# A change to a kernel

A Trainium2 kernel in raw Bass. Each change is traced through the code before it is run; then its result is given, and at the end why.

## The inputs

From the reference program:

~~~python
kernel_name = 'mk_perceiver_d1_seqx_r4_b5b664'
~~~

The reference program's inputs, by name, type and shape:

~~~text
x: float32 [64, 64, 256]
ctx_768: float32 [64, 256, 192]
L0_xattn_Wq: float32 [256, 512]
L0_xattn_Wk: float32 [192, 512]
L0_xattn_Wv: float32 [192, 512]
L0_xattn_Wo: float32 [512, 256]
L0_xattn_bo: float32 [256]
L0_attn_Wq: float32 [256, 256]
L0_attn_bq: float32 [256]
L0_attn_Wk: float32 [256, 256]
L0_attn_bk: float32 [256]
L0_attn_Wv: float32 [256, 256]
L0_attn_bv: float32 [256]
L0_attn_Wo: float32 [256, 256]
L0_attn_bo: float32 [256]
L0_attn_rw: float32 [16, 16, 64]
L0_ffn_router_w: float32 [256, 8]
L0_ffn_w_in: float32 [8, 256, 256]
L0_ffn_b_in: float32 [8, 256]
L0_ffn_w_out: float32 [8, 256, 256]
L0_ffn_b_out: float32 [8, 256]
~~~

## The kernel

This version passes the check below. Parts that the changes do not touch are left out, as marked.

~~~python
from contextlib import ExitStack
import concourse.bass as bass
from concourse import mybir
F32 = mybir.dt.float32
F32R = mybir.dt.float32r
U32 = mybir.dt.uint32
ALU = mybir.AluOpType
ACT = mybir.ActivationFunctionType
AX = mybir.AxisListType
P = 128
BANK = 512
LN_EPS = 1e-5
PHI_EPS = 1e-6
def after(engine, semaphore, value):
    if isinstance(value, int) and value <= 0:
        return
    engine.wait_ge(semaphore, value)
# ... lines 18 to 20 left out
def slot(tiles, t):
    return tiles[:, bass.ds(t, 1), :]
def linear_attention_weights(nc, stack, D, H, F):
    KD = D // P
    w = {}
    for name, cols in (("wq", D), ("wk", D), ("wv", D), ("wo", D), ("rw", H // KD * F)):
# ... lines 27 to 29 left out
    w["bias_raw"] = stack.enter_context(nc.sbuf_tensor("la_bias_raw", [P, 2, D], F32))
    w["bias_rows"] = stack.enter_context(nc.sbuf_tensor("la_bias_rows", [P, 2, D], F32R))
# ... lines 32 to 39 left out
def linear_attention_loads(sp, raw, w, Wq, bq, Wk, bk, Wv, bv, Wo, bo, rw):
    H, DK, F = rw.shape
    KD = Wq.shape[0] // P
    def matrices():
        for n, src in enumerate((Wq, Wk, Wv, Wo)):
            sp.dma_start(la_raw(raw, n, w), src.rearrange("(k p) n -> p k n", p=P)).then_inc(w["here"], 16)
    def biases():
        for i, b in enumerate((bq, bk)):
            sp.dma_start(w["bias_cols"][:, i, :], b.rearrange("(k p) -> p k", p=P), allow_slow_non_contiguous=True
                         ).then_inc(w["here"], 16)
        for i, b in enumerate((bv, bo)):
            for row in (0, 32):
                sp.dma_start(w["bias_raw"][row:row + 1, i, :], b.rearrange("(a n) -> a n", a=1)).then_inc(w["here"], 16)
    def features(k):
        sp.wait_ge(w["rw_zeroed"], 1)
        for i in range(H // KD):
            sp.dma_start(la_raw(raw, 4, w)[i * DK:(i + 1) * DK, k, i * F:(i + 1) * F], rw[k * (H // KD) + i, :, :]
                         ).then_inc(w["here"], 16)
    return [matrices, biases] + [lambda k=k: features(k) for k in range(KD)]
# ... lines 59 to 80 left out
def cross_attention(nc, x, ctx_in, Wq, Wk, Wv, Wo, bo, xres, ident, next_weights, next_inputs):
    NB, NQ, D = x.shape
# ... lines 83 to 87 left out
    NT = NB // TB
    UT = 2
    NU = NT // UT
    UTOK = UT * P
# ... lines 92 to 94 left out
    KD = D // P
# ... lines 96 to 99 left out
    with ExitStack() as stack:
        def sb(name, shape, dt=F32):
            return stack.enter_context(nc.sbuf_tensor(name, shape, dt))
        def sem(name):
            return stack.enter_context(nc.semaphore(name))
# ... lines 105 to 111 left out
        wo_hi = sb("wo_hi", [P, HP, D], F32R)
        wo_lo = sb("wo_lo", [P, HP, D], F32R)
        bo_raw = sb("bo_raw", [P, D])
        bo_rows = sb("bo_rows", [P, D], F32R)
# ... lines 116 to 129 left out
        xn = sb("xa_xn", [P, UT, D])
# ... lines 131 to 199 left out
        def _(sp):
            def load_ctx(t, buf):
                src = ctx_tiles[bass.ds(t, 1), :, :, :].rearrange("a p m d -> p (a m) d")
                sp.dma_start(ctx_nat[buf][:, :, 0:DC], src).then_inc(ctx_here[buf], 16)
                sp.dma_start(ctx_nat[buf][:, :, DC:2 * P], src[:, :, P:DC]).then_inc(ctx_here[buf], 16)
            def load_x(u):
                sp.dma_start(xres[:, bass.ds(UT * u, UT), :], x_tiles[:, bass.ds(UT * u, UT), :]).then_inc(x_here, 16)
            load_x(0)
            load_ctx(0, 0)
            load_split_rows(sp, 0, Wk)
            sp.dma_start(raw[:, 2:4, :], Wq.rearrange("(k p) n -> p k n", p=P)).then_inc(w_in[1], 16)
            load_ctx(1, 1)
            sp.wait_ge(x_here, 16)
            load_x(1)
            def loads(u):
                for a in range(2):
                    sp.wait_ge(ctxT_done, 4 * u + 2 * a - 2)
                    load_ctx(UT * u + a, a)
            def unit(u):
                loads(u)
                sp.wait_ge(x_here, 16 * u + 16)
                load_x(u + 1)
            parts = linear_attention_loads(sp, raw_flat, next_weights, *next_inputs)
            for n, part in enumerate(parts):
                unit(n + 1)
                sp.wait_ge(w_hi_done, WEIGHTS)
                sp.wait_ge(w_lo_done, WEIGHTS - 1)
                part()
            with sp.Fori(len(parts) + 1, NU - 1) as u:
# ... lines 229 to 259 left out
        def _(act):
# ... lines 261 to 275 left out
            def q_of(u, g):
                act.wait_ge(q_full, 2 * u + g + 1)
                src = turn_ps[:, :].rearrange("p (c i) -> p c i", i=NQ)
                for h in range(2):
                    rows = slice(h * DH, (h + 1) * DH)
                    dst = q_hi[rows, 2 * g:2 * g + 2, :, h * NQ:(h + 1) * NQ].rearrange("p a c i -> p (a c) i")
                    nc.scalar.activation(dst, src[rows], ACT.Copy, scale=SCALE).then_inc(q_hi_done, 1)
# ... lines 283 to 290 left out
            def oT_of(t):
                for b in range(TB):
                    act.wait_ge(o_full, TB * t + b + 1)
                    for h in range(2):
                        rows = slice(h * DH, (h + 1) * DH)
# ... lines 296 to 323 left out
            def tile(u, a, last):
                t = UT * u + a
                nxt = (a + 1) % 2
                more = not (last and a == 1)
# ... lines 328 to 331 left out
                if not last and a == 1:
# ... lines 333 to 338 left out
                if not last and a == 1:
# ... lines 340 to 347 left out
                if not last and a == 1:
# ... lines 349 to 365 left out
        def _(dve):
            def moments_of(u):
                for a in range(UT):
                    dve.wait_ge(x_here, 16 * u + 16)
                    nc.vector.bn_stats(stats[:, a, :], slot(xres, UT * u + a)).then_inc(stats_done, 1)
# ... lines 371 to 374 left out
                nc.vector.tensor_scalar(var_eps[:, :, :], moments[:, :, 1:2], LN_EPS, None, ALU.add).then_inc(var_done, 1)
            def xn_of(u):
                dve.wait_ge(rstd_done, u + 1)
                for a in range(UT):
                    nc.vector.tensor_scalar(xn[:, a:a + 1, :], slot(xres, UT * u + a), moments[:, a, 0:1], rstd[:, a, :],
# ... lines 380 to 399 left out
            def q_of(u, g):
                src = turn_ps[:, :].rearrange("p (c i) -> p c i", i=NQ)
                for h in range(2):
                    rows = slice(h * DH, (h + 1) * DH)
# ... lines 404 to 419 left out
            def oT_of(t):
                for b in range(TB):
                    for h in range(2):
                        rows = slice(h * DH, (h + 1) * DH)
                        cols = slice(b * NQ, (b + 1) * NQ)
# ... lines 425 to 428 left out
            def x_of(t):
                dve.wait_ge(out_full, t + 1)
                dst = slot(xres, t)
                nc.vector.tensor_tensor(dst, turn_ps[:, 0:D].unsqueeze(1), dst, ALU.add).then_inc(x_done, 1)
# ... lines 433 to 464 left out
            def tile(u, a, last):
                t = UT * u + a
                nxt = (a + 1) % 2
                more = not (last and a == 1)
# ... lines 469 to 475 left out
                if not last and a == 1:
# ... lines 477 to 482 left out
                if not last and a == 1:
# ... lines 484 to 489 left out
                if not last and a == 1:
# ... lines 491 to 494 left out
                if not last and a == 0:
# ... lines 496 to 499 left out
                if not last and a == 0:
# ... lines 501 to 513 left out
        def _(pe):
# ... lines 515 to 518 left out
            def turn_ctx(u, buf):
                t = UT * u + buf
                pe.wait_ge(ctx_here[buf], 32 * u + 32)
                after(pe, v_odd_done, 2 * t)
# ... lines 523 to 532 left out
            def keys(t, hp):
                if hp == 0:
                    pe.wait_ge(ctxT_done, 2 * t + 2)
                if hp == 0:
                    after(pe, v_even_done, 2 * t)
                elif hp == 3:
                    pe.wait_ge(kT_done, HP * t + 1)
                products(proj_ps[:, KEY_BANK[hp], :], context_pairs(wk_hi, wk_lo, True, slice(hp * P, (hp + 1) * P))
                         ).then_inc(k_full, 1)
            def values(t, m):
# ... lines 543 to 546 left out
                products(proj_ps[:, VALUE_BANK[m], :], context_pairs(wv_hi, wv_lo, False, slice(m * P, (m + 1) * P))
                         ).then_inc(v_full, 1)
            def turn_xn(u):
                pe.wait_ge(xn_done, UT * u + UT)
                after(pe, x_done, UT * u - 1)
# ... lines 552 to 556 left out
            def queries(u, g):
# ... lines 558 to 561 left out
                for i in range(2):
                    cols = slice((2 * g + i) * P, (2 * g + i + 1) * P)
# ... lines 564 to 567 left out
            def scores(u, a, n):
# ... lines 569 to 572 left out
                if n < TB:
                    after(pe, oT_done, 2 * TB * (t - 1) + 2 * n + 2)
# ... lines 575 to 580 left out
            def turn_probs(t, g):
# ... lines 582 to 584 left out
                if g == 0:
                    after(pe, x_done, t)
# ... lines 587 to 606 left out
            def project_out(t):
                pe.wait_ge(oT_done, 2 * TB * t + 2 * TB)
                products(turn_ps[:, 0:D],
# ... lines 610 to 628 left out
            def tile(u, a, last):
                t = UT * u + a
                more = not (last and a == 1)
# ... lines 632 to 638 left out
                if not last and a == 1:
# ... lines 640 to 643 left out
                if not last and a == 1:
# ... lines 645 to 648 left out
                if not last and a == 1:
                    queries(u + 1, 1)
                for g in range(4):
                    if more:
                        values(t + 1, g)
                    if g == 0 and not last and a == 1:
# ... lines 655 to 666 left out
def mixture_weights(nc, stack, raw_stack, E, D, H):
    KD, KH = D // P, H // P
# ... lines 669 to 671 left out
    for part in ("hi", "lo"):
        sb("win_" + part, [P, E, KD, H], F32R)
        sb("wout_" + part, [P, E, KH, D], F32R)
# ... lines 675 to 677 left out
    sb("b_out_raw", [P, D])
    sb("b_out_rows", [P, D], F32R)
    sb("raw_in", [P, E, KD, H], until=raw_stack)
    sb("raw_out", [P, E, KH, D], until=raw_stack)
# ... lines 682 to 685 left out
def load_mixture(sp, w, router_w, w_in, b_in, w_out, b_out):
    E, KD = w_in.shape[0], w_in.shape[1] // P
    for e in range(E):
        sp.dma_start(w["raw_in"][:, e, :, :], w_in[e].rearrange("(k p) n -> p k n", p=P)).then_inc(w["here"], 16)
        sp.dma_start(w["raw_out"][:, e, :, :], w_out[e].rearrange("(k p) n -> p k n", p=P)).then_inc(w["here"], 16)
        sp.dma_start(w["b_in_cols"][:, e, :], b_in[e].rearrange("(k p) -> p k", p=P),
                     allow_slow_non_contiguous=True).then_inc(w["here"], 16)
    for k in range(KD):
        sp.dma_start(w["raw_router"][:, k, :], router_w[k * P:(k + 1) * P, :]).then_inc(w["here"], 16)
    sp.wait_ge(w["zeroed"], 1)
    for n in range(3):
        sp.dma_start(w["b_out_raw"][n * MOE_LANE:n * MOE_LANE + E, :], b_out).then_inc(w["here"], 16)
def split_expert_hi(nc, act, w, e):
    act.wait_ge(w["here"], w["HERE"])
    for part, raw in (("win_hi", "raw_in"), ("wout_hi", "raw_out")):
        nc.scalar.activation(w[part][:, bass.ds(e, 1), :, :].rearrange("p e k n -> p (e k n)"),
                             w[raw][:, bass.ds(e, 1), :, :].rearrange("p e k n -> p (e k n)"), ACT.Copy
                             ).then_inc(w["hi_done"], 1)
def split_expert_lo(nc, pool, w, e):
    for n, (hi, lo, raw) in enumerate((("win_hi", "win_lo", "raw_in"), ("wout_hi", "wout_lo", "raw_out"))):
        pool.wait_ge(w["hi_done"], 2 * e + n + 1)
        views = [w[name][:, bass.ds(e, 1), :, :].rearrange("p e k n -> p (e k n)") for name in (lo, raw, hi)]
        nc.gpsimd.tensor_tensor(views[0], views[1], views[2].bitcast(F32), ALU.subtract).then_inc(w["lo_done"], 1)
def split_small_hi(nc, act, w):
    E = w["raw_router"].shape[2]
# ... lines 711 to 713 left out
    nc.scalar.activation(w["b_out_rows"][:, :], w["b_out_raw"][:, :], ACT.Copy).then_inc(w["small_hi_done"], 1)
def split_small_lo(nc, dve, w):
    E = w["raw_router"].shape[2]
# ... lines 717 to 719 left out
    rows = slice(2 * MOE_LANE, 3 * MOE_LANE)
    nc.vector.tensor_tensor(w["b_out_rows"][rows, :], w["b_out_raw"][rows, :], w["b_out_rows"][rows, :].bitcast(F32),
                            ALU.subtract).then_inc(w["small_lo_done"], 1)
def linear_attention(nc, weights, D, H, DK, F, xres, ident, next_weights, next_inputs):
    NT = xres.shape[1]
    UT = 2
    NU = NT // UT
    UTOK = UT * P
    TB = 2
    ROWS = P // TB
    KD = D // P
# ... lines 731 to 735 left out
    with ExitStack() as stack:
        def sb(name, shape, dt=F32):
            return stack.enter_context(nc.sbuf_tensor("la_" + name, shape, dt))
        def sem(name):
            return stack.enter_context(nc.semaphore("la_" + name))
# ... lines 741 to 750 left out
        xn = sb("xn", [P, UT, D])
# ... lines 752 to 761 left out
        o_nat = sb("o_nat", [P, UT, D])
# ... lines 763 to 801 left out
        E = next_inputs[1].shape[0]
        assert E + 1 < NU - 1
        @block.sync
        def _(sp):
            load_mixture(sp, next_weights, *next_inputs)
        @block.gpsimd
        def _(pool):
# ... lines 809 to 820 left out
            for n, (dst, value) in enumerate(fills):
                after(pool, consts_done, n)
                nc.gpsimd.memset(dst, value).then_inc(consts_done, 1)
# ... lines 824 to 832 left out
        def _(act):
# ... lines 834 to 843 left out
            def v_of(u):
                act.wait_ge(v_full, u + 1)
                for a in range(UT):
                    for b in range(TB):
                        rows = slice(b * ROWS, (b + 1) * ROWS)
                        src = ends_ps[rows, a * D:(a + 1) * D].rearrange("p (c h d) -> p c h d", h=2, d=DK)
                        nc.scalar.activation(v_ones[rows, a, :, b, :, 0:DK], src, ACT.Copy).then_inc(v_done, 1)
            def kv_of(t, a):
                act.wait_ge(kv_full, t + 1)
                for h in range(2):
                    rows = slice(h * F, (h + 1) * F)
                    src = sum_ps[rows, :, 0:GP * PAIR].rearrange("p g (c n) -> p g c n", n=2 * DV)[:, :, :, h * DV:(h + 1) * DV]
                    dst = kv[rows, a, :, :, h, :].rearrange("p (g c) b d -> p g (c b) d", g=2)
                    nc.scalar.activation(dst, src, ACT.Copy).then_inc(kv_done, 1)
            def oT_of(t, a):
                act.wait_ge(o_turned, t + 1)
                nc.scalar.activation(oT_hi[:, a, :, :].rearrange("p k n -> p (k n)"), (turn_ps, q_ps)[a][:, 0:D],
# ... lines 861 to 866 left out
            def unit(u, first, last):
# ... lines 868 to 870 left out
                if not last:
                    xnT_of(u + 1)
                kv_of(UT * u + 1, 1)
                if not last:
# ... lines 875 to 877 left out
                if not last:
# ... lines 879 to 889 left out
        def _(dve):
            def moments_of(u):
                for a in range(UT):
                    nc.vector.bn_stats(stats[:, a, :], slot(xres, UT * u + a)).then_inc(stats_done, 1)
# ... lines 894 to 897 left out
                nc.vector.tensor_scalar(var_eps[:, :, :], moments[:, :, 1:2], LN_EPS, None, ALU.add).then_inc(var_done, 1)
            def xn_of(u):
                dve.wait_ge(rstd_done, u + 1)
                for a in range(UT):
                    nc.vector.tensor_scalar(xn[:, a:a + 1, :], slot(xres, UT * u + a), moments[:, a, 0:1], rstd[:, a, :],
# ... lines 903 to 908 left out
            def qk_of(u, i):
                dve.wait_ge(qk_hi_done[i], KD * u + KD)
                for k in range(KD):
                    nc.vector.scalar_tensor_tensor(out=qk_lo[i][:, k, :], in0=(q_ps, k_ps)[i][:, k * UTOK:(k + 1) * UTOK],
                                                   scalar=bias_cols[:, i, k:k + 1], in1=qk_hi[i][:, k, :].bitcast(F32),
                                                   op0=ALU.add, op1=ALU.subtract).then_inc(qk_done[i], 1)
            def feat_of(u, n, dst):
                dve.wait_ge(feat_full, FEATS * u + n + 1)
                nc.vector.tensor_scalar(dst, feat_ps[:, n % 2, :], 0.0, PHI_EPS, ALU.max, ALU.add).then_inc(feat_done, 1)
# ... lines 918 to 922 left out
            def divide(t, a):
                dve.wait_ge(num_full, t + 1)
                for b in range(TB):
                    rows = slice(b * ROWS, (b + 1) * ROWS)
                    src = sum_ps[rows, :, 0:GP * PAIR].rearrange("p g (c b h d) -> p g c b h d", b=TB, h=2, d=DV)
                    nc.vector.tensor_scalar(den[rows, a, :].rearrange("p (g c h) -> p g c h", g=2, h=2),
                                            src[:, :, :, b, :, DK], PHI_EPS, None, ALU.add).then_inc(den_done, 1)
# ... lines 930 to 932 left out
                for b in range(TB):
                    rows = slice(b * ROWS, (b + 1) * ROWS)
                    for g in range(2):
                        src = sum_ps[rows, g, 0:GP * PAIR].rearrange("p (c b h d) -> p c b h d", b=TB, h=2, d=DV)
                        inv = inv_den[rows, a, g * 2 * GP:(g + 1) * 2 * GP].rearrange("p (c h) -> p c h", h=2)
                        dst = o_nat[rows, a, g * P:(g + 1) * P].rearrange("p (c h d) -> p c h d", h=2, d=DK)
                        nc.vector.tensor_tensor(dst, src[:, :, b, :, 0:DK], inv.unsqueeze(3).to_broadcast([ROWS, GP, 2, DK]),
                                                ALU.mult).then_inc(o_done, 1)
            def oT_of(t, a):
                dve.wait_ge(oT_hi_done, t + 1)
                nc.vector.tensor_tensor(oT_lo[:, a, :, :].rearrange("p k n -> p (k n)"), (turn_ps, q_ps)[a][:, 0:D],
                                        oT_hi[:, a, :, :].rearrange("p k n -> p (k n)").bitcast(F32), ALU.subtract
                                        ).then_inc(oT_done, 1)
            def x_of(u):
                dve.wait_ge(out_full, u + 1)
                dst = xres[:, bass.ds(UT * u, UT), :]
                nc.vector.tensor_tensor(dst, ends_ps[:, :].rearrange("p (a n) -> p a n", a=UT), dst, ALU.add
# ... lines 950 to 956 left out
            def unit(u, first, last):
# ... lines 958 to 961 left out
                if not last:
# ... lines 963 to 968 left out
                if not last:
# ... lines 970 to 972 left out
                if not last:
                    qk_of(u + 1, 0)
                divide(UT * u, 0)
                if not last:
# ... lines 977 to 990 left out
        def _(pe):
# ... lines 992 to 997 left out
            def turn_xn(u):
                pe.wait_ge(xn_done, UT * u + UT)
                after(pe, oT_done, UT * (u - 1))
# ... lines 1001 to 1005 left out
            def project_qk(u, i):
                pe.wait_ge(xnT_done, u + 1)
                if i == 0:
                    after(pe, oT_done, UT * (u - 1))
                w_hi, w_lo = split[("wq", "wk")[i]]
                for m in range(KD):
                    cols = slice(m * P, (m + 1) * P)
# ... lines 1013 to 1016 left out
            def project_v(u):
                after(pe, x_done, u - 1)
                w_hi, w_lo = split["wv"]
                for a in range(UT):
                    tok = slice(a * P, (a + 1) * P)
                    ins = products(ends_ps[:, a * D:(a + 1) * D],
                                   [(ones_rows[:, :], bias_rows[:, 0, :])] +
                                   [pair for k in range(KD) for pair in
                                    three(xnT_hi[:, k, tok], xnT_lo[:, k, tok], w_hi[:, k, :], w_lo[:, k, :])])
                ins.then_inc(v_full, 1)
            def k_features(u, a):
                pe.wait_ge(qk_done[1], KD * u + KD)
                tok = slice(a * P, (a + 1) * P)
                for k in range(KD):
                    n = KD * a + k
                    after(pe, feat_done, FEATS * u + max(n - 1, 0))
                    products(feat_ps[:, n % 2, :], three(qk_hi[1][:, k, tok], qk_lo[1][:, k, tok],
                                                         rw_hi[:, k, :], rw_lo[:, k, :])).then_inc(feat_full, 1)
            def q_features(u, c):
# ... lines 1036 to 1039 left out
                for i in range(2):
                    k, pair = (2 * c + i) // GP, (2 * c + i) % GP
                    cols = slice(pair * P, (pair + 1) * P)
# ... lines 1043 to 1045 left out
            def sum_kv(u, a):
                t = UT * u + a
                if a == 0:
                    pe.wait_ge(v_done, UT * TB * u + UT * TB)
                    after(pe, o_done, 2 * TB * t)
# ... lines 1051 to 1058 left out
            def numerators(u, a):
# ... lines 1060 to 1065 left out
                tok = slice(a * P, (a + 1) * P)
                for c in range(HP):
                    out = sum_ps[:, c // GP, (c % GP) * PAIR:(c % GP + 1) * PAIR]
                    ins = nc.tensor.matmul(out, q_feat[:, c, tok],
# ... lines 1070 to 1079 left out
            def project_out(u, a, last_v):
                t = UT * u + a
                pe.wait_ge(oT_done, t + 1)
                if a == 0:
                    pe.wait_ge(v_done, last_v)
                w_hi, w_lo = split["wo"]
                ins = products(ends_ps[:, a * D:(a + 1) * D],
                         [(ones_rows[:, :], bias_rows[:, 1, :])] +
                         [pair for k in range(KD) for pair in
                          three(oT_hi[:, a, k, :], oT_lo[:, a, k, :], w_hi[:, k, :], w_lo[:, k, :])])
                if a == UT - 1:
                    ins.then_inc(out_full, 1)
            turn_xn(0)
            pe.wait_ge(weights["lo_done"], len(LA_PIECES) + 1)
            project_qk(0, 0)
            project_qk(0, 1)
            pe.wait_ge(consts_done, CONSTS)
            project_v(0)
            def unit(u, first, last):
                V_DONE = UT * TB * (u + 1)
                k_features(u, 0)
                if not first:
                    project_out(u - 1, 0, V_DONE)
                    turn_o(u - 1, 1, KD * u + KD)
                k_features(u, 1)
                sum_kv(u, 0)
                if not first:
                    project_out(u - 1, 1, V_DONE)
                q_features(u, 0)
                q_features(u, 1)
                if not last:
                    turn_xn(u + 1)
                sum_kv(u, 1)
                q_features(u, 2)
                q_features(u, 3)
                if not last:
                    project_qk(u + 1, 0)
                numerators(u, 0)
                if not last:
                    project_qk(u + 1, 1)
                    project_v(u + 1)
                turn_o(u, 0)
                numerators(u, 1)
            unit(0, True, False)
            with pe.Fori(1, NU - 1) as u:
                unit(u, False, False)
            unit(NU - 1, False, True)
            project_out(NU - 1, 0, UT * TB * NU)
            turn_o(NU - 1, 1, KD * NU)
            project_out(NU - 1, 1, UT * TB * NU)
def mixture(nc, weights, xres, ident, out):
    _, E, KD, H = weights["win_hi"].shape
    D = KD * P
    TOP = 2
    NT = xres.shape[1]
    UT = 4
    NU = NT // UT
# ... lines 1137 to 1143 stand in the diff
        def sb(name, shape, dt=F32):
            return stack.enter_context(nc.sbuf_tensor("moe_" + name, shape, dt))
        def sem(name):
            return stack.enter_context(nc.semaphore("moe_" + name))
        win_hi, win_lo, wout_hi, wout_lo = (weights[n] for n in ("win_hi", "win_lo", "wout_hi", "wout_lo"))
        router = weights["router"]
        b_in_cols, b_out_rows = weights["b_in_cols"], weights["b_out_rows"]
        expert_ids = sb("expert_ids", [P, UT, E])
        scratch = sb("scratch", [P, 1])
        stats = sb("stats", [P, UT, 6])
        moments = sb("moments", [P, UT, 2])
        var_eps = sb("var_eps", [P, UT, 1])
        rstd = sb("rstd", [P, UT, 1])
        minus_half = sb("minus_half", [P, UT, 1])
        xn = sb("xn", [P, UT, D])
        xnT_hi = [sb(f"xnT_hi{i}", [P, KD, UTOK], F32R) for i in range(2)]
        xnT_lo = [sb(f"xnT_lo{i}", [P, KD, UTOK], F32R) for i in range(2)]
        logitsT = sb("logitsT", [P, UTOK])
        part_sums = sb("part_sums", [P, UT, 2 * E])
        logit_sums = sb("logit_sums", [P, UT, E])
        neg_max = sb("neg_max", [P, UT, 1])
        shifted = sb("shifted", [P, UT, E])
        exps = sb("exps", [P, UT, E])
        exp_sum = sb("exp_sum", [P, UT, 1])
        inv_sum = sb("inv_sum", [P, UT, 1])
        probs = sb("probs", [P, UT, E])
        top_p = sb("top_p", [P, UT, 8])
        top_id = sb("top_id", [P, UT, 8], U32)
        top_idf = sb("top_idf", [P, UT, 8])
        is_first = sb("is_first", [P, UT, E])
        is_second = sb("is_second", [P, UT, E])
        chosen = sb("chosen", [P, UT, E])
        gates = [sb(f"gates{i}", [P, UT, E]) for i in range(2)]
        gate_parts = sb("gate_parts", [P, UT, P])
        gatesT = [sb(f"gatesT{i}", [P, UTOK], F32R) for i in range(2)]
        h = [sb(f"h{i}", [P, KH, UTOK]) for i in range(2)]
        h_hi = [sb(f"h_hi{i}", [P, KH, UTOK], F32R) for i in range(2)]
        h_lo = [sb(f"h_lo{i}", [P, KH, UTOK], F32R) for i in range(2)]
        h_ps = stack.enter_context(nc.psum_tensor("moe_h_ps", [P, 4, BANK], F32))
        y_ps = stack.enter_context(nc.psum_tensor("moe_y_ps", [P, 2, BANK], F32))
        aux_ps = stack.enter_context(nc.psum_tensor("moe_aux_ps", [P, 2, BANK], F32))
        zeroed = sem("zeroed")
        ids_done = sem("ids_done")
        consts_done = sem("consts_done")
        stats_done = sem("stats_done")
        moments_done = sem("moments_done")
        var_done = sem("var_done")
        rstd_done = sem("rstd_done")
        xn_done = sem("xn_done")
        xn_turned = sem("xn_turned")
        xnT_hi_done = sem("xnT_hi_done")
        xnT_done = sem("xnT_done")
        logits_full = sem("logits_full")
        logitsT_done = sem("logitsT_done")
        logits_turned = sem("logits_turned")
        shifted_done = sem("shifted_done")
        exps_done = sem("exps_done")
        route = sem("route")
        gates_turned = sem("gates_turned")
        gatesT_done = sem("gatesT_done")
        h_full = sem("h_full")
        gelu_done = sem("gelu_done")
        h_hi_done = sem("h_hi_done")
# ... lines 1207 to 1212 stand in the diff
        block = stack.enter_context(nc.Block())
# ... lines 1214 to 1220 stand in the diff
        def _(pool):
            nc.gpsimd.iota(expert_ids[:, :, :], pattern=[[0, UT], [1, E]], base=0, channel_multiplier=0,
                           allow_small_or_imprecise_dtypes=True).then_inc(ids_done, 1)
            pool.wait_ge(ids_done, 1)
            pool.wait_ge(consts_done, CONSTS)
            with pool.Fori(0, NU) as u:
                pool.wait_ge(var_done, u + 1)
                nc.gpsimd.tensor_tensor(rstd[:, :, :], var_eps[:, :, :], minus_half[:, :, :], ALU.pow
                                        ).then_inc(rstd_done, 1)
        @block.scalar
        def _(act):
            def xnT_of(u, u_parity):
                for k in range(KD):
                    act.wait_ge(xn_turned, KD * u + k + 1)
                    nc.scalar.activation(xnT_hi[u_parity][:, k, :], aux_ps[:, k, :], ACT.Copy).then_inc(xnT_hi_done, 1)
            def exps_of(u):
                act.wait_ge(shifted_done, u + 1)
                nc.scalar.activation(exps[:, :, :], shifted[:, :, :], ACT.Exp).then_inc(exps_done, 1)
            def logitsT_of(u):
                act.wait_ge(logits_full, u + 1)
                nc.scalar.activation(logitsT[0:2 * E, :], aux_ps[0:2 * E, 0, :], ACT.Copy).then_inc(logitsT_done, 1)
            def gatesT_of(u, u_parity):
                act.wait_ge(gates_turned, u + 1)
                nc.scalar.activation(gatesT[u_parity][:, :], aux_ps[:, 0, :], ACT.Copy).then_inc(gatesT_done, 1)
            def hidden_of(u, e):
                i = e % 2
                for m in range(KH):
                    act.wait_ge(h_full, KH * (E * u + e) + m + 1)
                    nc.scalar.activation(h[i][:, m, :], h_ps[:, 2 * i + m, :], ACT.Gelu_apprx_tanh,
                                         bias=b_in_cols[:, e, m:m + 1]).then_inc(gelu_done, 1)
                for m in range(KH):
                    act.wait_ge(gelu_done, KH * (E * u + e) + m + 1)
                    nc.scalar.activation(h_hi[i][:, m, :], h[i][:, m, :], ACT.Copy).then_inc(h_hi_done, 1)
            xnT_of(0, 0)
# ... lines 1255 to 1273 stand in the diff
                unit(2 * v, 0, False)
                unit(2 * v + 1, 1, False)
            unit(NU - 2, 0, False)
            unit(NU - 1, 1, True)
        @block.vector
        def _(dve):
            def moments_of(u):
                for a in range(UT):
                    nc.vector.bn_stats(stats[:, a, :], slot(xres, UT * u + a)).then_inc(stats_done, 1)
                settle(nc, stats_done, UT * u + UT, scratch[:, :])
                for a in range(UT):
                    nc.vector.bn_aggr(moments[:, a, :], stats[:, a, :]).then_inc(moments_done, 1)
                dve.wait_ge(moments_done, UT * u + UT)
                nc.vector.tensor_scalar(var_eps[:, :, :], moments[:, :, 1:2], LN_EPS, None, ALU.add).then_inc(var_done, 1)
            def xn_of(u):
                dve.wait_ge(rstd_done, u + 1)
                for a in range(UT):
                    nc.vector.tensor_scalar(xn[:, a:a + 1, :], slot(xres, UT * u + a), moments[:, a, 0:1], rstd[:, a, :],
                                            ALU.subtract, ALU.mult).then_inc(xn_done, 1)
            def xnT_of(u, u_parity):
                for k in range(KD):
                    dve.wait_ge(xnT_hi_done, KD * u + k + 1)
                    nc.vector.tensor_tensor(xnT_lo[u_parity][:, k, :], aux_ps[:, k, :], xnT_hi[u_parity][:, k, :].bitcast(F32), ALU.subtract
                                            ).then_inc(xnT_done, 1)
            def shift_of(u):
                dve.wait_ge(logits_turned, u + 1)
                nc.vector.tensor_copy(part_sums[:, :, :], aux_ps[:, 1, :].rearrange("p (a n) -> p a n", a=UT)[:, :, 0:2 * E]
                                      ).then_inc(route, 1)
                dve.wait_ge(route, ROUTE * u + 1)
                lg = logit_sums[:, :, :]
                nc.vector.tensor_tensor(lg, part_sums[:, :, 0:E], part_sums[:, :, E:2 * E], ALU.add).then_inc(route, 1)
                dve.wait_ge(route, ROUTE * u + 2)
                nc.vector.tensor_reduce(neg_max[:, :, :].rearrange("p a o -> p (a o)"), lg, AX.X, ALU.max, negate=True
                                        ).then_inc(route, 1)
                dve.wait_ge(route, ROUTE * u + 3)
                nc.vector.tensor_tensor(shifted[:, :, :], lg, neg_max[:, :, :].to_broadcast([P, UT, E]), ALU.add
                                        ).then_inc(shifted_done, 1)
            def gates_of(u, u_parity):
                step = ROUTE * u + 3
                dve.wait_ge(exps_done, u + 1)
                nc.vector.tensor_reduce(exp_sum[:, :, :].rearrange("p a o -> p (a o)"), exps[:, :, :], AX.X, ALU.add
                                        ).then_inc(route, 1)
                dve.wait_ge(route, step + 1)
                nc.vector.reciprocal(inv_sum[:, :, :], exp_sum[:, :, :]).then_inc(route, 1)
                dve.wait_ge(route, step + 2)
                nc.vector.tensor_tensor(probs[:, :, :], exps[:, :, :], inv_sum[:, :, :].to_broadcast([P, UT, E]), ALU.mult
                                        ).then_inc(route, 1)
                settle(nc, route, step + 3, scratch[:, :])
                for a in range(UT):
                    nc.vector.max(top_p[:, a, :], probs[:, a, :]).then_inc(route, 1)
                settle(nc, route, step + 3 + UT, scratch[:, :])
                for a in range(UT):
                    nc.vector.max_index(top_id[:, a, :], top_p[:, a, :], probs[:, a, :]).then_inc(route, 1)
                dve.wait_ge(route, step + 3 + 2 * UT)
                nc.vector.tensor_copy(top_idf[:, :, :], top_id[:, :, :]).then_inc(route, 1)
                dve.wait_ge(route, step + 4 + 2 * UT)
                for n, same in enumerate((is_first, is_second)):
                    nc.vector.tensor_tensor(same[:, :, :], expert_ids[:, :, :],
                                            top_idf[:, :, n:n + 1].to_broadcast([P, UT, E]), ALU.is_equal).then_inc(route, 1)
                dve.wait_ge(route, step + 6 + 2 * UT)
                nc.vector.tensor_tensor(chosen[:, :, :], is_first[:, :, :], is_second[:, :, :], ALU.add).then_inc(route, 1)
                dve.wait_ge(route, step + 7 + 2 * UT)
                nc.vector.tensor_tensor(gates[u_parity][:, :, :], probs[:, :, :], chosen[:, :, :], ALU.mult).then_inc(route, 1)
                dve.wait_ge(route, step + 8 + 2 * UT)
                for lane in (0, 2):
                    nc.vector.tensor_copy(gate_parts[:, :, lane * LANE:lane * LANE + E].bitcast(F32R), gates[u_parity][:, :, :]
                                          ).then_inc(route, 1)
                dve.wait_ge(route, step + 10 + 2 * UT)
                nc.vector.tensor_tensor(gate_parts[:, :, LANE:LANE + E], gates[u_parity][:, :, :], gate_parts[:, :, 0:E], ALU.subtract
                                        ).then_inc(route, 1)
            def hidden_of(u, e):
                i = e % 2
                for m in range(KH):
# ... lines 1347 to 1356 stand in the diff
                        ins = nc.vector.scalar_tensor_tensor(out=dst, in0=y_ps[:, j, i * D:(i + 1) * D].unsqueeze(1),
# ... lines 1358 to 1370 stand in the diff
            moments_of(0)
            xn_of(0)
            xnT_of(0, 0)
            shift_of(0)
            dve.wait_ge(ids_done, 1)
            dve.wait_ge(zeroed, 2)
            gates_of(0, 0)
# ... lines 1378 to 1390 stand in the diff
                            xnT_of(u + 1, 1 - i)
                        if e == 5:
# ... lines 1393 to 1399 stand in the diff
                unit(2 * v, 0, False)
                unit(2 * v + 1, 1, False)
            unit(NU - 2, 0, False)
            unit(NU - 1, 1, True)
        @block.tensor
        def _(pe):
            def products(out, pairs):
                for n, (w, m) in enumerate(pairs):
                    ins = nc.tensor.matmul(out, w, m, start=n == 0, stop=n == len(pairs) - 1)
                return ins
            def three(w_hi, w_lo, m_hi, m_lo):
                return [(w_hi, m_hi), (w_lo, m_hi), (w_hi, m_lo)]
# ... lines 1412 to 1419 stand in the diff
            def logits(u, i):
                pe.wait_ge(xnT_done, KD * u + KD)
                products(aux_ps[0:2 * E, 0, :],
                         [(router[:, k, :], part[i][:, k, :]) for k in range(KD) for part in (xnT_hi, xnT_lo)]
                         ).then_inc(logits_full, 1)
            def turn_logits(u):
                pe.wait_ge(logitsT_done, u + 1)
                for a in range(UT):
                    ins = nc.tensor.transpose(aux_ps[:, 1, a * P:(a + 1) * P], logitsT[:, a * P:(a + 1) * P], ident[:, :])
                ins.then_inc(logits_turned, 1)
            def turn_gates(u):
                pe.wait_ge(route, ROUTE * u + ROUTE)
                for a in range(UT):
                    ins = nc.tensor.transpose(aux_ps[:, 0, a * P:(a + 1) * P], gate_parts[:, a, :], ident[:, :])
                ins.then_inc(gates_turned, 1)
            def hidden(u, u_parity, e):
                i = e % 2
                if e == 0:
                    pe.wait_ge(xnT_done, KD * u + KD)
                for m in range(KH):
                    after(pe, gelu_done, KH * E * u + max(KH * (e - 2) + m + 1, 0))
                    cols = slice(m * P, (m + 1) * P)
                    products(h_ps[:, 2 * i + m, :],
                             [pair for k in range(KD) for pair in
# ... lines 1444 to 1469 stand in the diff
            pe.wait_ge(weights["lo_done"], 2 * E)
            logits(0, 0)
            turn_logits(0)
            hidden(0, 0, 0)
# ... lines 1474 to 1500 stand in the diff
                unit(2 * v, 0, False)
                unit(2 * v + 1, 1, False)
            unit(NU - 2, 0, False)
            unit(NU - 1, 1, True)
def perceiver_block(nc, x, ctx, xattn, attn, ffn, out):
    NT = x.shape[0] * x.shape[1] // P
    with ExitStack() as stack:
        xres = stack.enter_context(nc.sbuf_tensor("xres", [P, NT, x.shape[2]], F32))
        ident = stack.enter_context(nc.sbuf_tensor("ident", [P, P], F32))
        H, DK, F = attn[-1].shape
        weights = linear_attention_weights(nc, stack, x.shape[2], H, F)
        cross_attention(nc, x, ctx, *xattn, xres, ident, weights, attn)
        with ExitStack() as raw_stack:
            expert_weights = mixture_weights(nc, stack, raw_stack, *ffn[1].shape)
            linear_attention(nc, weights, x.shape[2], H, DK, F, xres, ident, expert_weights, ffn)
        mixture(nc, expert_weights, xres, ident, out)
_XATTN = ["L0_xattn_Wq", "L0_xattn_Wk", "L0_xattn_Wv", "L0_xattn_Wo", "L0_xattn_bo"]
_ATTN = ["L0_attn_Wq", "L0_attn_bq", "L0_attn_Wk", "L0_attn_bk", "L0_attn_Wv", "L0_attn_bv", "L0_attn_Wo", "L0_attn_bo",
         "L0_attn_rw"]
_FFN = ["L0_ffn_router_w", "L0_ffn_w_in", "L0_ffn_b_in", "L0_ffn_w_out", "L0_ffn_b_out"]
def kernel(**inputs):
    import numpy as _np
    import concourse.bacc as _bacc
    from concourse.bass_utils import run_bass_kernel_spmd as _run
    nc = _bacc.Bacc("TRN2", target_bir_lowering=False, num_devices=1)
    arrays, aps = {}, {}
    for name in ["x", "ctx_768"] + _XATTN + _ATTN + _FFN:
        a = _np.ascontiguousarray(inputs[name])
        arrays[f"in_{name}"] = a
        aps[name] = nc.dram_tensor(f"in_{name}", a.shape, mybir.dt.from_np(a.dtype), kind="ExternalInput").ap()
    out = nc.dram_tensor("out", inputs["x"].shape, F32, kind="ExternalOutput").ap()
    perceiver_block(nc, aps["x"], aps["ctx_768"], [aps[n] for n in _XATTN], [aps[n] for n in _ATTN],
                    [aps[n] for n in _FFN], out)
    return _run(nc, [arrays], core_ids=[0]).results[0]["out"]
~~~

## The check

Each version is built for the chip and then run in the instruction-level simulator with its race detector on. The run must end, and the outputs must be finite and agree with the reference within bounds. A version can fail by a data race, a semaphore race, a deadlock, NaN or inf, wrong values, a read of memory that it has not written, or a refusal by the build. The simulator fills memory that was never written with NaN and refuses most reads of bytes that still belong to an earlier tile.

## Change 1, to the kernel above

~~~diff
--- before.py
+++ after.py
@@ -1137,7 +1137,6 @@
     UTOK = UT * P
     KH = H // P
     LANE = MOE_LANE
-    USES = E + 1
     assert UTOK == BANK and 2 * D == BANK and TOP == 2
     out_tiles = out.rearrange("(t b) q d -> (b q) t d", b=P // out.shape[1])
     with ExitStack() as stack:
@@ -1207,6 +1206,8 @@
         h_done = sem("h_done")
         y_full = sem("y_full")
         y_done = sem("y_done")
+        biases_full = sem("biases_full")
+        biases_done = sem("biases_done")
         stored = sem("stored")
         CONSTS = 1
         ROUTE = 7 + 2 * UT + 7
@@ -1214,7 +1215,7 @@
         @block.sync
         def _(sp):
             with sp.Fori(0, NU) as u:
-                sp.wait_ge(y_done, 2 * USES * u + 2 * USES)
+                sp.wait_ge(y_done, 2 * E * u + 2 * E)
                 sp.dma_start(out_tiles[:, bass.ds(UT * u, UT), :], xres[:, bass.ds(UT * u, UT), :]).then_inc(stored, 16)
             sp.wait_ge(stored, 16 * NU)
         @block.gpsimd
@@ -1255,19 +1256,21 @@
             act.wait_ge(zeroed, 2)
             logitsT_of(0)
             exps_of(0)
+            hidden_of(0, 0)
             gatesT_of(0, 0)
             def unit(u, i, last):
-                for e in range(E):
+                for e in range(1, E):
                     hidden_of(u, e)
                     if not last:
-                        if e == 3:
+                        if e == 4:
                             xnT_of(u + 1, 1 - i)
-                        if e == 4:
+                        if e == 5:
                             logitsT_of(u + 1)
-                        if e == 5:
+                        if e == 6:
                             exps_of(u + 1)
-                        if e == 7:
-                            gatesT_of(u + 1, 1 - i)
+                if not last:
+                    hidden_of(u + 1, 0)
+                    gatesT_of(u + 1, 1 - i)
             unit(0, 0, False)
             unit(1, 1, False)
             with act.Fori(1, NU // 2 - 1) as v:
@@ -1347,10 +1350,12 @@
                     dve.wait_ge(h_hi_done, KH * (E * u + e) + m + 1)
                     nc.vector.tensor_tensor(h_lo[i][:, m, :], h[i][:, m, :], h_hi[i][:, m, :].bitcast(F32), ALU.subtract
                                             ).then_inc(h_done, 1)
-            def add_expert(u, u_parity, use, e):
+            def add_expert(u, u_parity, e):
+                if e == 2:
+                    dve.wait_ge(biases_done, u + 1)
                 for j in range(2):
-                    dve.wait_ge(y_full, 2 * (USES * u + use) + j + 1)
-                    after(dve, y_done, 2 * USES * u + max(2 * use + j - 1, 0))
+                    dve.wait_ge(y_full, 2 * (E * u + e) + j + 1)
+                    after(dve, y_done, 2 * E * u + 2 * e + j - 1)
                     for i in range(2):
                         a = 2 * j + i
                         dst = slot(xres, UT * u + a)
@@ -1358,13 +1363,12 @@
                                                              scalar=gates[u_parity][:, a, e:e + 1], in1=dst,
                                                              op0=ALU.mult, op1=ALU.add)
                     ins.then_inc(y_done, 1)
-            def add_biases(u, use):
-                for j in range(2):
-                    dve.wait_ge(y_full, 2 * (USES * u + use) + j + 1)
-                    dve.wait_ge(y_done, 2 * USES * u + max(2 * use + j - 1, 0))
-                    dst = xres[:, bass.ds(UT * u + 2 * j, 2), :]
-                    nc.vector.tensor_tensor(dst, y_ps[:, j, :].rearrange("p (i n) -> p i n", i=2), dst, ALU.add
-                                            ).then_inc(y_done, 1)
+            def add_biases(u):
+                dve.wait_ge(biases_full, u + 1)
+                dve.wait_ge(y_done, 2 * E * u + 4)
+                dst = xres[:, bass.ds(UT * u, UT), :]
+                nc.vector.tensor_tensor(dst, aux_ps[:, :, :].rearrange("p j (i n) -> p (j i) n", i=2), dst, ALU.add
+                                        ).then_inc(biases_done, 1)
             nc.vector.memset(minus_half[:, :, :], -0.5).then_inc(consts_done, 1)
             nc.vector.memset(gate_parts[:, :, :], 0.0).then_inc(zeroed, 1)
             nc.vector.memset(logitsT[:, :], 0.0).then_inc(zeroed, 1)
@@ -1378,13 +1382,15 @@
             def unit(u, i, last):
                 hidden_of(u, 0)
                 hidden_of(u, 1)
-                add_expert(u, i, 0, 0)
-                add_biases(u, 1)
-                for e in range(2, E):
+                add_expert(u, i, 0)
+                hidden_of(u, 2)
+                add_expert(u, i, 1)
+                add_biases(u)
+                for e in range(3, E):
                     hidden_of(u, e)
-                    add_expert(u, i, e, e - 1)
+                    add_expert(u, i, e - 1)
                     if not last:
-                        if e == 2:
+                        if e == 3:
                             moments_of(u + 1)
                             xn_of(u + 1)
                         if e == 4:
@@ -1393,7 +1399,7 @@
                             shift_of(u + 1)
                         if e == 6:
                             gates_of(u + 1, 1 - i)
-                add_expert(u, i, E, E - 1)
+                add_expert(u, i, E - 1)
             unit(0, 0, False)
             unit(1, 1, False)
             with dve.Fori(1, NU // 2 - 1) as v:
@@ -1412,8 +1418,7 @@
             def turn_xn(u, k):
                 if k == 0:
                     pe.wait_ge(xn_done, UT * u + UT)
-                    after(pe, gatesT_done, u)
-                    after(pe, shifted_done, u)
+                    after(pe, biases_done, u)
                 for a in range(UT):
                     ins = nc.tensor.transpose(aux_ps[:, k, a * P:(a + 1) * P], xn[:, a, k * P:(k + 1) * P], ident[:, :])
                 ins.then_inc(xn_turned, 1)
@@ -1444,26 +1449,23 @@
                               three(win_hi[:, e, k, cols], win_lo[:, e, k, cols], xnT_hi[u_parity][:, k, :],
                                     xnT_lo[u_parity][:, k, :])]
                              ).then_inc(h_full, 1)
-            def outputs(u, use, e):
+            def outputs(u, e):
                 i = e % 2
                 pe.wait_ge(h_done, KH * (E * u + e) + KH)
                 for j in range(2):
-                    after(pe, y_done, 2 * USES * u + max(2 * use + j - 1, 0))
+                    after(pe, y_done, 2 * E * u + 2 * e + j - 1)
                     for n in range(2):
                         tok = slice((2 * j + n) * P, (2 * j + n + 1) * P)
                         ins = products(y_ps[:, j, n * D:(n + 1) * D],
                                        [pair for k in range(KH) for pair in
                                         three(h_hi[i][:, k, tok], h_lo[i][:, k, tok], wout_hi[:, e, k, :], wout_lo[:, e, k, :])])
                     ins.then_inc(y_full, 1)
-            def biases(u, u_parity, use):
+            def biases(u, u_parity):
                 pe.wait_ge(gatesT_done, u + 1)
-                for j in range(2):
-                    pe.wait_ge(y_done, 2 * USES * u + max(2 * use + j - 1, 0))
-                    for n in range(2):
-                        tok = slice((2 * j + n) * P, (2 * j + n + 1) * P)
-                        ins = nc.tensor.matmul(y_ps[:, j, n * D:(n + 1) * D], gatesT[u_parity][:, tok], b_out_rows[:, :],
-                                               start=True, stop=True)
-                    ins.then_inc(y_full, 1)
+                for a in range(UT):
+                    ins = nc.tensor.matmul(aux_ps[:, a // 2, (a % 2) * D:(a % 2 + 1) * D],
+                                           gatesT[u_parity][:, a * P:(a + 1) * P], b_out_rows[:, :], start=True, stop=True)
+                ins.then_inc(biases_full, 1)
             turn_xn(0, 0)
             turn_xn(0, 1)
             pe.wait_ge(weights["small_lo_done"], 2)
@@ -1474,27 +1476,27 @@
             hidden(0, 0, 1)
             turn_gates(0)
             def unit(u, i, last):
-                outputs(u, 0, 0)
+                outputs(u, 0)
                 hidden(u, i, 2)
-                biases(u, i, 1)
-                outputs(u, 2, 1)
+                biases(u, i)
+                outputs(u, 1)
                 for e in range(3, E):
                     hidden(u, i, e)
-                    outputs(u, e, e - 1)
+                    if e == 6 and not last:
+                        turn_logits(u + 1)
+                    outputs(u, e - 1)
                     if not last:
-                        if e == 3:
+                        if e == 4:
                             turn_xn(u + 1, 0)
                             turn_xn(u + 1, 1)
-                        if e == 4:
+                        if e == 5:
                             logits(u + 1, 1 - i)
-                        if e == 5:
-                            turn_logits(u + 1)
                 if not last:
                     hidden(u + 1, 1 - i, 0)
-                outputs(u, E, E - 1)
+                    turn_gates(u + 1)
+                outputs(u, E - 1)
                 if not last:
                     hidden(u + 1, 1 - i, 1)
-                    turn_gates(u + 1)
             unit(0, 0, False)
             unit(1, 1, False)
             with pe.Fori(1, NU // 2 - 1) as v:
~~~

### Trace

1. The hunks in order.
 - `USES` is removed.
 - Semaphores `biases_full` and `biases_done` are added.
 - The store wait becomes `2 * E * u + 2 * E` on `y_done`.
 - ACT: `hidden_of(0, 0)` comes before `gatesT_of(0, 0)`; the unit starts at e=1, its hooks shift by one, and `hidden_of(u + 1, 0)` and `gatesT_of` close it.
 - DVE: `add_expert` loses `use` and gains a `biases_done` wait at e=2; `add_biases` reads both `aux_ps` banks and adds into four `xres` slots; the unit is reordered.
 - PE: `turn_xn` waits on `biases_done` in place of `gatesT_done` and `shifted_done`; `outputs` is renumbered; `biases` writes `aux_ps` banks 0 and 1; the unit is reordered.

2. Does E equal 8? The old hook `e == 7` fed `gatesT_of(u+1)`, so E is at least 8. With `2 * E` logits partitions, E=8 fits. `route` counts 17 + 2·UT after shift: ROUTE = 7+8+7 = 22. Per unit: 3 in the shift (copy, add, reduce), then 1+1+1+4+4+1+2+1+1+2+1 = 19. The sum is 22, which agrees.

3. `y_done` counts. Per unit there are E experts × 2 = 16. `add_expert(u,e)` j waits for `y_full` 16u+2e+j+1 and `y_done` 16u+2e+j-1. At u=0, e=0, j=0 the value is -1, which `after` skips. For u=1, e=0, j=0 the value is 15, so the previous unit's j=0 add of expert 7 is done (the 15th). In a Fori the value is an expression with u≥2, positive. PE `outputs(u,e)` j waits for 16u+2e+j-1, which is the add of (e-1, j), the last reader of bank j. Bank 0 and bank 1 both fit. In `add_expert`, the `xres` slots of j were last written by (e-1, j), which is increment 16u+2(e-1)+j+1 = 16u+2e+j-1. That closes it. Only the second `ins` (i=1) increments; i=0 of the same pair precedes it on the in-order DVE queue, as it did before.

4. Ordering of biases against experts on `xres`. `add_biases` waits for `y_done` 16u+4, so experts 0 and 1 are both added. Expert 2 waits for `biases_done` u+1. The DVE order is h0, h1, a0, h2, a1, biases, h3, a2. Expert 3's add follows expert 2's count. Closed. The store wait 16u+16 comes after expert 7, which follows biases, so the store sees everything. The four `xres` slots are covered by `biases_done`, transitively through the e=2 wait before its increment.

5. Operand legality of `add_biases`. `dst` is [P, 4, 256]; the input is `aux_ps` [P, 2, 512] rearranged "p j (i n) -> p (j i) n". Merging j and i needs stride j = 2·stride i = 512, and the banks are contiguous, so it merges. D=256 follows from `2 * D == BANK`. One PSUM input and one SBUF input meet the limit the Trainium skill's PSUM page gives. The instruction spans two banks of PSUM; the same page measures VectorE patterns stepping into the next bank of the same partition. Each matmul output, 256 columns, stays inside a bank.

6. `start=True` in the shared bank: two matmuls per bank, each with start and stop. The second clears the first's bits, not its data, and nothing accumulates later, so this is harmless.

7. Hazards on `aux_ps`. Round for u+1: turn_xn writes banks 0,1; ACT and DVE read; logits writes bank 0; ACT logitsT reads; turn_logits writes bank 1; DVE shift reads; turn_gates writes bank 0; ACT gatesT reads; biases writes banks 0,1; DVE reads; next turn_xn.
 - turn_xn(u+1) waits for `biases_done` u+1 when called with argument u+1: `after(pe, biases_done, u)` inside gives u+1. Correct. Is the DVE read of logits in bank 1 also past? biases follows it.
 - logits(u+1) waits for `xnT_done` KD(u+1)+KD: DVE is done with both banks, and ACT before it through `xnT_hi_done`. Closed.
 - turn_logits writes bank 1 after `logitsT_done`. Closed.
 - turn_gates writes bank 0 after `route` is full; gates depends on exps, on shifted, on logits_turned, on logitsT_done. ACT's read of bank 0 is past. Closed.
 - biases waits for `gatesT_done` u+1, so ACT's bank 0 read is over. Bank 1 was last read by shift's `tensor_copy` (route +1), which precedes gates' final route; turn_gates waited for that on PE. Closed, including for the removed `shifted_done` wait.

8. `gatesT[u_parity]` is rewritten at u+2, after gates_turned, long after biases(u), which `biases_done` orders through turn_xn. `gate_parts` is rewritten in gates_of(u+1): the PE transposes of u must have read it. gates_of(u+1) follows exps on ACT, and through it logits and turn_xn, which sit on PE after turn_gates(u); the gates_turned increment gates ACT's gatesT, then biases. Closed. `gates[u_parity]` at u+2 follows add_expert(u,7) on the same queue, with waits between.

9. Deadlock: PE order in unit u: outputs 0, hidden 2, biases, outputs 1, hidden 3, outputs 2, hidden 4, outputs 3, turn_xn, hidden 5, outputs 4, logits, hidden 6, turn_logits, outputs 5, hidden 7, outputs 6, hidden(u+1,0), turn_gates, outputs 7, hidden(u+1,1).
 - ACT: h1, h2, h3, h4, xnT, h5, logitsT, h6, exps, h7, h(u+1,0), gatesT.
 - DVE: h0, h1, a0, h2, a1, biases, h3, a2 + moments and xn, h4, a3, xnT, h5, a4, shift, h6, a5, gates, h7, a6, a7.
 - turn_xn needs xn_done (DVE after a2, which needs outputs 2) and biases_done. Fine. ACT xnT after h4; PE hidden 4 precedes turn_xn. ACT h5 needs hidden 5, issued after turn_xn. Fine.
 - DVE xnT after a3, outputs 3 precedes turn_xn. Fine.
 - logits needs xnT_done; ACT logitsT after h5, whose hidden 5 precedes. turn_logits needs logitsT_done; it stands after hidden 6. Fine. DVE shift after a4; outputs 4 precedes logits. Then a5 needs outputs 5, which follows turn_logits. Fine.
 - ACT exps after h6 needs shift, and shift needs turn_logits; fine. DVE gates needs exps. DVE h6 precedes a5. hidden 7 needs gelu of expert 5; done. outputs 6 needs h_done 6, DVE h6, before gates. Fine.
 - hidden(u+1,0) needs gelu of expert 6 and xnT_done. turn_gates needs gates, on DVE after a5. Fine. outputs 7 needs h7, on DVE after gates; fine.
 - ACT h(u+1,0) needs hidden(u+1,0), fine.

10. Buffers `h`/`h_hi`/`h_lo`. Which waits guard ACT rewriting h[i] for expert e+2? hidden_of's ACT waits are only `h_full` and `gelu_done`. For e of 2 and up, hidden(e) waits only for gelu_done of e-2. On ACT, h[0] for e=2 overwrites h read by DVE h_lo of e=0, and h_hi[0] read by outputs(e=0). hidden(e) on PE comes after outputs(e-2) in program order in the old unit: hidden 2 after outputs 0, hidden 3 after outputs 1. outputs(e-2) waits for `h_done`, and PE matmuls complete in order, so h_full of e implies both. New: hidden(u+1,0) follows outputs 6; hidden(u+1,1) follows outputs 7; hidden 2 follows outputs 0. Closed. DVE's h_lo rewrite waits for h_hi_done, hence likewise.
 h_ps bank: hidden(u+1,0) waits for gelu value KH·E·(u+1)+max(KH(0-2)+m+1,0) = KH·E·(u+1): all gelus of unit u, including expert 7.

11. Question: can ACT satisfy that? The max clamps to 0, so hidden(u+1,0) needs gelu of expert 7 as well; ACT does h7 before h(u+1,0), and hidden 7 is issued earlier. Fine. hidden(u+1,1) likewise clamps to the same value.

12. xnT buffers: xnT_of(u+1) writes parity 1-i, last read by hidden(u-1,…,7), earlier on PE than the transposes. Prologue: hidden(0,0,0), logits, turn, hidden(0,0,1), turn_gates; ACT h(0,0) then gatesT; DVE gates_of(0,0) then unit. ACT h(0,0) needs only hidden 0. Fine. `xn`: xn_of(u+1) rewrites xn after biases_full on DVE, itself after turn_xn(u). `logitsT` at u+1 is read by turn_logits(u) earlier on PE.

13. biases at expert loop: last unit has no u+1 calls; ACT does e=1..7 and stops. The h(u,0) counts are covered by unit u-1. `expert_ids` and `exps` keep their chains: exps_of(u+1) rewrites after shifted_done(u+1), behind DVE's reads in gates. Semaphore peaks are small and fewer on `y_done`.

14. Every suspicion closed. The riskiest new access is biases writing `aux_ps` bank 1, closed by turn_gates' `route` wait and by `pe.wait_ge(gatesT_done, u + 1)`; the next is turn_xn, closed by `after(pe, biases_done, u)`. A pass is forecast, with remaining risk in the race detector.

Verdict before the run: it passes the check (chance of passing: 85 in 100).

### Result

The version passed the check.

## Why change 1 passed

A near version failed with a data race:

~~~text
RaceCondition: Single-core race (core 0)
READ(xres) without proper synchronization with prior op WRITE(xres) which is DVE instruction #1571, but this READ is only synchronized with DVE instructions through #1570.
Prior Instruction I-4120 : DVE TensorTensor wait:S[moe_y_done]>=4 out=[dt.float32@xres_set:[[8192, 128], [1, 1024]]] in=[dt.float32@moe_aux_ps_set:[[1024, 128], [1, 1024]], dt.float32@xres_set:[[8192, 128], [1, 1024]]] op=AluOpType.add  update:S[moe_biases_done]++1
[cut]
~~~

From that version to this one:

~~~diff
--- before.py
+++ after.py
@@ -1352,4 +1352,6 @@
                                             ).then_inc(h_done, 1)
             def add_expert(u, u_parity, e):
+                if e == 2:
+                    dve.wait_ge(biases_done, u + 1)
                 for j in range(2):
                     dve.wait_ge(y_full, 2 * (E * u + e) + j + 1)
~~~

The likeliest place to break is `xres`, which `add_biases` now updates across all four slots of the unit between two expert adds. `dve.wait_ge(y_done, 2 * E * u + 4)` covers the adds of experts 0 and 1, but `add_biases` itself increments only `biases_done`. Expert 2 reads the same slots next, and its own waits are on `y_full` and on `y_done` at 2·E·u + 3 and + 4. Neither of these counts the bias add.

The line that closes it is `if e == 2: dve.wait_ge(biases_done, u + 1)`. The near version lacked exactly those two lines. Its message names the bias add: a TensorTensor waiting on `moe_y_done>=4` (u = 0), reading 1024 elements per partition of `moe_aux_ps` and writing 1024 per partition of `xres`, with update `moe_biases_done`. Synchronization reached only #1570 while that write is #1571. The reader is not named; it is likely the first add of `add_expert(0, …, 2)`.

The deciding rule is in the message: to the race detector, order on one Vector queue does not make a read after a write safe without a wait or an explicit drain.

On `aux_ps`, `gatesT_done` before the bias matmuls and `biases_done` before the next `turn_xn` keep writers behind readers.

On a chip. No chip run of this version is shown, and a pass in the simulator leaves that open.

The trace in hindsight. Step 4 decided it: "Expert 2 waits for `biases_done` u+1" is the line whose absence raced.

Step 3 is false for e=2 in "the `xres` slots of j were last written by (e-1, j)": the bias add writes them after expert 1, so the `y_done` wait alone does not close it, and step 4's wait does. For e=0 no expert of the unit has written them yet.

Step 5 credits the PSUM page with the measurement of VectorE patterns stepping into the next bank; it stands on the SBUF page.

Step 9 is incomplete in "hidden(u+1,0) needs gelu of expert 6": the clamped value is KH·E·(u+1), all of unit u, expert 7 included. Steps 10 and 11 complete it, and no cycle results.

Step 12 is false in "Prologue: hidden(0,0,0), logits, turn": the code issues `logits(0, 0)`, `turn_logits(0)`, then `hidden(0, 0, 0)`.

Step 2's E = 8, used in the counts of 16, is partly a guess: the old `e == 7` hook gives only E of at least 8. Step 2 is false in "`route` counts 17 + 2·UT after shift": the count after the shift is 11 + 2·UT, which is the 19 it then adds up, and ROUTE is 14 + 2·UT = 22.

Step 14 ranks `aux_ps` as riskiest, while the near run broke at `xres`. The pass settles the doubt about the race detector, for the simulator only.

To carry over. When an in-place update moves to its own completion semaphore, check that the next reader of those bytes waits on that semaphore or for another increment that covers the update, such as that of a later Vector compute instruction, or, on the same Vector queue, comes behind such a wait or an explicit drain, because the queue alone is not enough and waits on the old counter for increments made before the update do not cover it.
